# A change to a kernel

A Trainium2 kernel in raw Bass. Each change is traced through the code before it is run; then its result is given, and at the end why.

## The inputs

From the reference program:

~~~python
kernel_name = 'mk_gnn_preln_d2_gnn_r8_c65a3f'
~~~

The reference program's inputs, by name, type and shape:

~~~text
x: float32 [12500, 128]
src: int32 [212500]
dst: int32 [212500]
edge_attr_128: float32 [212500, 128]
L0_gnn_W: float32 [128, 128]
L0_gnn_a: float32 [4, 64]
L1_gnn_W_weight: float32 [384, 128]
L1_gnn_b_weight: float32 [128]
L1_gnn_W_gate: float32 [384, 128]
L1_gnn_b_gate: float32 [128]
~~~

## The kernel

This version passes the check below. Parts that the changes do not touch are left out, as marked.

~~~python
from contextlib import ExitStack
import concourse.bass as bass
from concourse import mybir
P = 128
F = 128
HEADS, HD = 4, 32
J = 8
GE = J * P
U = 4
V = 8
C = 4
PN = 128
# ... lines 13 to 16 left out
B = 32
# ... lines 18 to 20 left out
FAR = -8.0
H = P // 2
# ... lines 23 to 26 left out
AX = mybir.AxisListType
# ... lines 28 to 30 left out
def gnn_kernel(nc, x, src, dst, edge_attr, W, a, W_weight, b_weight, W_gate, b_gate, out):
    N, E = x.shape[0], src.shape[0]
    G = -(-E // (GE * U)) * U
    PAD = N + P
    PAD_SRC = -(-N // P) * P
    FULL, REST = E // GE, E % GE
# ... lines 37 to 41 left out
    GU, GV = G // U, G // V
    GC = G + U
# ... lines 44 to 49 left out
    with ExitStack() as ctx:
        def sb(name, shape, dt=F32):
            return ctx.enter_context(nc.sbuf_tensor(name, shape, dt))
        def sem(name):
            return ctx.enter_context(nc.semaphore(name))
        def sems(name, n):
            return [sem(f"{name}{i}") for i in range(n)]
# ... lines 57 to 60 left out
        x1 = dram("x1", [N + P, F])
# ... lines 62 to 64 left out
        table_a = dram("table_a", [N + P, 2 * F])
        table_b = dram("table_b", [N + P, 2 * F])
        parts = dram("parts", [(G + 1) * GE, YW])
        iota_n = sb("iota_n", [P, P])
        iota_p = sb("iota_p", [P, 1])
        iota_b = sb("iota_b", [P, 2, B, J], BF16)
        iota_m = sb("iota_m", [P, 4, B])
        place = sb("place", [P, KH])
        dump = sb("dump", [P, J])
# ... lines 74 to 80 stand in the diff
        zeros = sb("zeros", [P, 2 * F])
        masks = sb("masks", [P, B], I32)
        middle = sb("middle", [P, 1])
        eps = sb("eps", [P, 1])
        less_three = sb("less_three", [P, 1])
        tail = sb("tail", [P, 4, YW])
        w0 = sb("w0", [P, F])
        a_diag = sb("a_diag", [P, 2 * HEADS])
        w0t = sb("w0t", [P, TW + HEADS])
# ... lines 90 to 92 left out
        bias = sb("bias", [P, 2 * F])
# ... lines 94 to 97 left out
        pos = sb("pos", [P, GC, J])
        ends = sb("ends", [P, 4])
        base = sb("base", [P, G + 1])
# ... lines 101 to 105 left out
        win_i = sb("win_i", [P, G + 1], I32)
# ... lines 107 to 112 left out
        start_src = sb("start_src", [P, KH])
        win_src = sb("win_src", [P, KH])
        win_src_i = sb("win_src_i", [P, KH], I32)
# ... lines 116 to 126 stand in the diff
        std = sb("std", [P, XU, C])
        rstd = sb("rstd", [P, XU, C])
# ... lines 129 to 132 left out
        sd0 = sb("sd0", [P, XU, C, 3, HEADS], BF16)
        sd_rest = sb("sd_rest", [P, XU, C, HEADS])
# ... lines 135 to 147 left out
        lin = sb("lin", [P, J, HEADS])
        dst_score = sb("dst_score", [P, J, HEADS])
        to_edge = sb("to_edge", [P, 2, GE])
        to_node = sb("to_node", [P, 2, GE])
        msg = sb("msg", [P, 2, GE])
        x1w = sb("x1w", [P, F])
# ... lines 154 to 164 stand in the diff
        to_edge_b = to_edge[:, 0, :].bitcast(BF16)[:, 0:GE]
        ab = rows[:].rearrange("p s j f -> p s (j f)")[:, :, 0:2 * C * 2 * F].rearrange(
            "p s (h c f) -> p s h c f", h=2, c=C)
        flat_gat = gat[:].rearrange("p s f -> p (s f)")
        eat = flat_gat[:, 0:4 * 4 * P].rearrange("p (r h n) -> p r h n", r=2, h=2)
# ... lines 170 to 175 stand in the diff
        table_of = [h % 4 for h in range(2 * V)]
        near = hot[:, :, 0:J * H].rearrange("p s (a n u) -> p s a n u", a=2, n=H)
        iota_h = hot[:, 0, J * H:J * H + J // 2 * H].rearrange("p (n u) -> p n u", n=H)
        back = hot[:, 1, J * H:J * H + U * J].rearrange("p (s j) -> p s j", s=U)
        ids = t0[:].rearrange("p s c f -> p (s c f)")[:, 0:2 * GE].bitcast(I32).rearrange("p (c e) -> p c e", c=2)
        rel_rows = tail[:].rearrange("p c f -> p (c f)")[:, 0:GE].bitcast(BF16).rearrange("p (c e) -> p c e", c=2)
        def prep_int(k):
            return rows[:, k].rearrange("p j f -> p (j f)")[:, 0:2 * GE].bitcast(I32).rearrange(
# ... lines 184 to 192 left out
        consts, weights, w_ps, w_sb = sem("consts"), sem("weights"), sem("w_ps"), sem("w_sb")
        edges_in = sem("edges_in")
        prep_dve, prep_diag, prep_ps = sem("prep_dve"), sem("prep_diag"), sem("prep_ps")
        real_up, turned, idx_up = sem("real_up"), sem("turned"), sem("idx_up")
# ... lines 197 to 199 left out
        windows_known = sem("windows_known")
        tails = sem("tails")
        x_in = sems("x_in", XU)
        x_copied, t_stored = sem("x_copied"), sems("t_stored", XU)
        node_dve, node_var, node_std, node_xn = sem("node_dve"), sem("node_var"), sem("node_std"), sem("node_xn")
        node_rstd, node_scales, node_xd = sem("node_rstd"), sem("node_scales"), sem("node_xd")
        node_tp, node_ht, node_ps, half_up = sem("node_tp"), sem("node_ht"), sem("node_ps"), sem("half_up")
        node_out, scores_dve, scores_up = sem("node_out"), sem("scores_dve"), sem("scores_up")
        a_first, a_second, b_first, b_second = sem("a_first"), sem("a_second"), sem("b_first"), sem("b_second")
        nodes_done = sem("nodes_done")
        past_waits = sem("past_waits")
        pass_dve = sems("pass_dve", 3)
        pass_go, pass_done = sems("pass_go", 3), sems("pass_done", 3)
        rel_up, ids_in = sems("rel_up", 2), sem("ids_in")
        spread_up, to_edge_up = sems("spread_up", 2), sems("to_edge_up", 2)
        slot_up, msgs0, expanded = sem("slot_up"), sem("msgs0"), sem("expanded")
        gathered, sdw_in = sems("gathered", V), sems("sdw_in", U)
        dve0, to_node0 = sem("dve0"), sem("to_node0")
        acc_up, copied0 = sem("acc_up"), sem("copied0")
        x1_in, x1_st = sem("x1_in"), sem("x1_st")
# ... lines 220 to 227 stand in the diff
        placed = sems("placed", U)
        all_placed = sem("all_placed")
        rows_in, aw_in = sems("rows_in", U), sems("aw_in", U)
        back_up, near_up, to_node2, to_edge_ps, to_edge2 = sem("back_up"), sem("near_up"), sem("to_node2"), sem("to_edge_ps"), sem("to_edge2")
        z2_up, pre_up, acts, m_up = sem("z2_up"), sem("pre_up"), sem("acts"), sem("m_up")
        sum_up, copied2 = sem("sum_up"), sem("copied2")
        zeroed, added, sums_added = sem("zeroed"), sems("added", 4), sem("sums_added")
        both_in, out_st, both_added = sems("both_in", 6), sems("out_st", 6), sem("both_added")
        late_added = sem("late_added")
# ... lines 237 to 251 left out
        def sums_c(k):
            at = (to_node, to_edge, msg, xt, t0, hot)[k % 6]
            at = at[:].rearrange({3: "p a b -> p (a b)", 4: "p a b c -> p (a b c)"}[len(at.shape)])
            return (at.bitcast(F32) if k % 6 == 5 else at)[:, 0:LC]
        def sums_d(k):
            at = (srcf, dstf, src_i, pos, key, xn)[k % 6]
            at = at[:].rearrange({3: "p a b -> p (a b)", 4: "p a b c -> p (a b c)"}[len(at.shape)])
# ... lines 259 to 265 left out
        def _(sp):
# ... lines 267 to 377 left out
            with sp.Fori(0, passes2) as w:
                sp.wait_ge(pass_go[2], w + 1)
                sp.sem_inc(past_waits, 1)
                with sp.Fori(0, GU) as i:
                    for s in range(U):
                        sp.wait_ge(pre_up, 2 * (U * (w * GU + i) + s + 1))
                        load_rows(U * i + s, s)
                        for side in range(2):
                            first = sp.value_load(win_src_i[0:1, bass.ds(2 * (U * i + s) + side, 1)], min_val=0, max_val=N)
# ... lines 387 to 403 left out
        def _(pool):
            step = [0]
            def const(ins):
                step[0] += 1
                ins.then_inc(consts, 1)
                pool.wait_ge(consts, step[0])
# ... lines 410 to 425 left out
            const(nc.gpsimd.iota(dump_k[:], [[P, J]], base=G * GE - MIDDLE, channel_multiplier=1,
                                 allow_small_or_imprecise_dtypes=True))
            const(nc.gpsimd.iota(iota_m[:], [[0, 4], [1, B]], base=0, channel_multiplier=0,
                                 allow_small_or_imprecise_dtypes=True))
            const(nc.gpsimd.iota(iota_u, [[0, B], [1, J]], base=0, channel_multiplier=0,
                                 allow_small_or_imprecise_dtypes=True))
            const(nc.gpsimd.affine_select(out=ident[:], in_=ones[:], pattern=[[-1, P]], compare_op=ALU.is_equal,
                                          fill=0.0, base=0, channel_multiplier=1))
            const(nc.gpsimd.affine_select(out=before_3[:], in_=ones[0:B, :].rearrange("p (r n) -> p r n", r=4),
# ... lines 435 to 442 stand in the diff
            const(nc.gpsimd.memset(zeros[:], 0.0))
            for at, n, mask, less in ((0, B, LOW - 1, LOW // 2), (B, B, 0x3FFFF - (LOW - 1), MIDDLE), (2 * B, 2 * B, 0, 0)):
                const(nc.gpsimd.memset(masks[at:at + n, :], mask))
                const(nc.gpsimd.memset(middle[at:at + n, :], float(less)))
            const(nc.gpsimd.memset(tail[:], 0.0))
            const(nc.gpsimd.memset(tail[:, :, 2 * F:2 * F + 1], float(PAD_SRC)))
            const(nc.gpsimd.memset(dstf[:, G:GC, :], float(PAD)))
# ... lines 450 to 455 left out
            for s in range(XU):
                at = N + P // XU * s
                for table, empty, done in ((score_dst, zeros[:].bitcast(BF16)[0:P // XU, 0:3 * HEADS], t_stored),
                                           (table_b, zeros[0:P // XU, :], t_stored)):
                    pool.dma_start(table[at:at + P // XU, :], empty).then_inc(done[s], 16)
            pool.dma_start(table_a[N:N + P, :], zeros[:]).then_inc(tails, 16)
            pool.dma_start(x1[N:N + P, :], zeros[:, 0:F]).then_inc(tails, 16)
# ... lines 463 to 465 left out
            for k in range(4):
                at = E + k * per
# ... lines 468 to 538 left out
            with pool.Fori(0, passes2) as w:
                pool.wait_ge(pass_go[2], w + 1)
                pool.sem_inc(past_waits, 1)
                with pool.Fori(0, GV) as i:
                    turn = pool.snap(w * GV + i)
                    for s in range(V):
                        q = V * turn + s
                        first = [pool.value_load(win_src_i[0:1, bass.ds(2 * (V * i + s) + a, 1)], min_val=0, max_val=N)
# ... lines 547 to 559 left out
        def _(pe):
# ... lines 561 to 566 left out
            for k, (g0, n) in enumerate(CH):
                for s in range(2):
                    pe.wait_ge(real_up, 2 * k + s + 1)
                    for j in range(J):
                        mmi = pe.transpose(ps[:, 4 * k + 2 * s + j // 4, (j % 4) * P:(j % 4) * P + n],
# ... lines 572 to 574 left out
            def node_turned(layer, t, s):
# ... lines 576 to 580 left out
                for c in range(C):
                    mmi = pe.transpose(tp[:, c * PN:(c + 1) * PN], xn[0:PN, s, c, :], ident[0:PN, 0:PN])
                mmi.then_inc(node_tp, 1)
            def node_products(layer, t, s):
# ... lines 585 to 589 left out
                for c in range(C):
# ... lines 591 to 593 left out
                    mmi = pe.matmul(ps[0:PN, c, 0:width], ht[:, s % 2, c * PN:(c + 1) * PN], wt[:, 0:width],
                                    start=True, stop=True)
                    if layer == 1 and c % 2 == 1:
                        mmi.then_inc(half_up, 1)
                if layer == 0:
                    mmi.then_inc(node_ps, 1)
            def limits():
                pe.wait_ge(prep_diag, 1)
                for c in range(4):
                    mmi = pe.matmul(ps[:, 4 + c // 2, (c % 2) * P:(c % 2) * P + P], ones[:], diag[:, c, :],
                                    start=True, stop=True)
                mmi.then_inc(prep_ps, 1)
            def nodes(layer):
# ... lines 607 to 612 left out
                with pe.Fori(0, T // XU - (1 - layer)) as i:
                    for s in range(XU):
                        t = XU * (i + 1 - layer) + s
# ... lines 616 to 627 stand in the diff
            pe.matmul(ps[:, 0, :], zero_b[:, 0:P], zero_b[:, 0:2 * 2 * F], start=True, stop=False)
            with pe.Fori(0, GU) as i:
                for s in range(U):
                    pe.wait_ge(hist_hot, U * i + s + 1)
                    for h in range(2):
                        mmi = pe.matmul(ps[:, 0, 2 * F * h:2 * F * (h + 1)],
                                        hot_r[:, s, 0, B // 2 * h:B // 2 * (h + 1), :].rearrange("p b u -> p (b u)"),
                                        hot_r[:, s, 2].rearrange("p b u -> p (b u)"), start=False, stop=False,
                                        skip_group_check=True)
                    mmi.then_inc(hist_ps, 1)
            pe.matmul(ps[:, 0, :], zero_b[:, 0:P], zero_b[:, 0:2 * 2 * F], start=False, stop=True).then_inc(hist_ps, 1)
            pe.wait_ge(hist_up, 1)
            for h in range(2):
                mmi = pe.matmul(ps[:, 1, 0:B], same[:, h, :], hist[:, h, :], start=(h == 0), stop=(h == 1))
            mmi.then_inc(total_ps, 1)
            pe.wait_ge(first_up, 1)
            pe.matmul(ps[:, 0, 0:1], before_3[:].rearrange("p r n -> p (r n)"), total[0:B, 1, B - 1:B], start=True,
                      stop=True).then_inc(first_ps, 1)
            pe.wait_ge(counted_up, 1)
# ... lines 647 to 661 stand in the diff
                    mmi = pe.matmul(ps[:, 7, j * B:J * B], twice,
                                    hot_j[:, s, j, 2, :].unsqueeze(1).to_broadcast([P, J - j, B]),
                                    start=(j == 0), stop=(j == J - 1), skip_group_check=True)
                mmi.then_inc(counts_ps, 1)
            def sum_messages(s, q):
# ... lines 667 to 707 stand in the diff
                    turn = pe.snap(w * GU + i + 1)
                    for s in range(U):
                        by_dst_step(s, U * turn + s, i + 1, turn, w, False)
                q = w * G + G
# ... lines 712 to 724 stand in the diff
            def turn_edges(s, q, turn):
                pe.wait_ge(ea_in[s], 32 * (turn + 1))
                for h in range(2):
                    pe.wait_ge(ea_t, 2 * q + h + 1)
                    for j in range(4 * h, 4 * h + 4):
                        mmi = pe.transpose(ps[:, 2 + h, (j % 4) * P:(j % 4 + 1) * P],
                                           ea[:, s, j * F:(j + 1) * F], ident[:])
# ... lines 732 to 738 stand in the diff
                    pe.wait_ge(part_up, 4 * q + k + 1)
                    for j in range(2 * k, 2 * k + 2):
# ... lines 741 to 743 left out
                        mmi = pe.matmul(z, to_edge[:, s % 2, j * P:(j + 1) * P], nodes_w[:, s, :],
                                        start=False, stop=True)
                    mmi.then_inc(z1_up, 1)
# ... lines 747 to 753 stand in the diff
                    for s in range(U):
                        q = U * turn + s
                        turn_edges((s + 1) % U, q + 1, turn if s < U - 1 else turn + 1)
                        edge_products(s, q, q + w, i, turn)
                turn = pe.snap(w * GU + GU - 1)
# ... lines 759 to 764 left out
            def turn_over(s, q):
                pe.wait_ge(to_node2, q + 1)
                for u in range(J // 2):
                    mmi = pe.transpose(turned_near(s)[:, u * P:(u + 1) * P],
                                       near[:, s, :, :, u].rearrange("p a n -> p (a n)"), ident_b[:])
                mmi.then_inc(to_edge_ps, 1)
            def add_sources(s, q, turn):
                pe.wait_ge(to_edge2, q + 1)
                pe.wait_ge(aw_in[s], 32 * (turn + 1))
                for u in range(J // 2):
                    if u % 2 == 0:
                        pe.wait_ge(pre_up, 2 * (U - 1) + 2 * q + u // 2 + 1)
                    for a in range(2):
                        mmi = pe.matmul(ps[:, 4 + u // 2 * 2 + a, (u % 2) * 2 * F:(u % 2 + 1) * 2 * F],
# ... lines 779 to 782 left out
            def sum_rows(s, q):
# ... lines 784 to 786 left out
                for u in range(J // 2):
                    for a in range(2):
                        at = (u // 2 * 4 + 2 * a + u % 2) * F
                        mmi = pe.matmul(ps[a * H:(a + 1) * H, 2 + a, 0:F], by_src[:, s, u, a, :],
# ... lines 791 to 809 left out
        def _(act):
# ... lines 811 to 822 left out
            act.sem_inc(copied0, 2)
            act.sem_inc(node_xn, XU)
            act.sem_inc(copied2, 2)
            act.sem_inc(x1_st, 16)
            act.sem_inc(node_out, 1)
# ... lines 828 to 833 stand in the diff
                    for s, to in enumerate((srcf, dstf)):
                        act.wait_ge(turned, 2 * k + s + 1)
                        for h in range(2):
                            nc.scalar.activation(
                                to[:, g0:g0 + n, 4 * h:4 * h + 4].rearrange("p g j -> p j g"),
                                ps[:, 4 * k + 2 * s + h, :].rearrange("p (j g) -> p j g", j=4)[:, :, 0:n],
                                ACT.Copy).then_inc(idx_up, 1)
            def root(n, s):
                act.wait_ge(node_var, n + 1)
                nc.scalar.activation(std[0:PN, s, :], mv[0:PN, s, :, 1], ACT.Sqrt,
                                     bias=eps[0:PN, :]).then_inc(node_std, 1)
            def normalise(n, s):
                act.wait_ge(node_scales, n + 1)
                for c in range(C // 2, C):
                    ins = nc.scalar.activation(xn[0:PN, s, c, :], xt[0:PN, s, c, :], ACT.Identity,
                                               scale=rstd[0:PN, s, c:c + 1], bias=shifts[0:PN, s, c:c + 1])
                ins.then_inc(node_xn, 1)
            def turned_out(layer, t, s):
                act.wait_ge(node_tp, t + layer * T + 1)
                nc.scalar.activation(ht[:, s % 2], tp[:, 0:NT], ACT.Relu).then_inc(node_ht, 1)
# ... lines 854 to 867 left out
            def nodes(layer):
# ... lines 869 to 882 left out
                with act.Fori(0, T // XU - 1) as i:
# ... lines 884 to 888 left out
            nodes(0)
            act.wait_ge(x_copied, 16 * LAST)
# ... lines 891 to 919 stand in the diff
                for h in range(2):
                    act.wait_ge(ea_tp, 2 * q + h + 1)
                    nc.scalar.activation(eat[:, s % 2, h, :], ps[:, 2 + h, :], ACT.Copy).then_inc(ea_t, 1)
            def evict_rows(s, q, turn):
                act.wait_ge(placed[s], 16 * J * turn + 32)
                for k in range(4):
                    act.wait_ge(z1_up, 4 * U + 4 * q + k + 1)
                    nc.scalar.activation(rows[:, s, 2 * k:2 * k + 2, 0:2 * F],
                                         ps[:, 4 + k, :].rearrange("p (j f) -> p j f", j=2),
                                         ACT.Copy).then_inc(part_up, 1)
# ... lines 930 to 959 left out
            def count_back(s, g, round):
                act.wait_ge(rows_in[s], 16 * round + 16)
                for a in range(2):
                    ins = nc.scalar.activation(back[:, s, 4 * a:4 * a + 4],
# ... lines 964 to 1000 left out
            act.sem_inc(past_waits, 1)
# ... lines 1002 to 1007 left out
        @block.vector
        def _(dve):
# ... lines 1010 to 1015 stand in the diff
            dve.sem_inc(z2_up, 8)
            dve.sem_inc(m_up, 2)
# ... lines 1018 to 1024 left out
            def link(ins):
                step[0] += 1
                ins.then_inc(prep_dve, 1)
# ... lines 1028 to 1030 left out
            nc.vector.tensor_copy(w0t[:, F:TW + HEADS], ps[:, 1, 0:2 * HEADS]).then_inc(w_sb, 1)
            nc.vector.tensor_copy(bias[:], ps[:, 2, 0:2 * F]).then_inc(w_sb, 1)
# ... lines 1033 to 1068 left out
            def take_stats(layer, t, i, s):
                n = t + layer * T
                dve.wait_ge(x_in[s], 16 * (i + slot_rounds(s, layer) + 1))
                for c in range(C):
                    ins = nc.vector.bn_stats(stats[0:PN, s, c, :], xt[0:PN, s, c, :])
# ... lines 1074 to 1076 left out
                for c in range(C):
                    ins = nc.vector.bn_aggr(mv[0:PN, s, c, :], stats[0:PN, s, c, :])
# ... lines 1079 to 1139 left out
            def windows(phase, w, done):
                to, to_i, at, step = (win_src, win_src_i, start_src, H) if phase == 2 else (win, win_i, start, P)
                ops = 3 if phase == 2 else 7
                dve.wait_ge(pass_done[phase], done)
                nc.vector.tensor_scalar(to[:], at[:], float(N), None, ALU.min).then_inc(pass_dve[phase], 1)
                if phase < 2:
                    nc.vector.tensor_scalar(win_row[:], start_row[:], float(N), None, ALU.min).then_inc(
                        pass_dve[phase], 1)
                dve.wait_ge(pass_dve[phase], ops * w + (1 if phase == 2 else 2))
                nc.vector.tensor_copy(to_i[:], to[:]).then_inc(pass_dve[phase], 1)
                nc.vector.tensor_scalar(at[:], at[:], float(step), None, ALU.add).then_inc(pass_dve[phase], 1)
                if phase < 2:
                    nc.vector.tensor_scalar(start_row[:], start_row[:], float(step), None, ALU.add).then_inc(
                        pass_dve[phase], 1)
                    for c in range(2):
                        nc.vector.tensor_scalar(
                            rel_rows[:, c, :].rearrange("g (j p) -> g j p", j=J),
                            ids[:, c, :].rearrange("g (p j) -> g j p", j=J), win_row[:, c:c + 1], None,
                            ALU.subtract).then_inc(pass_dve[phase], 1)
                dve.wait_ge(pass_dve[phase], ops * w + ops)
                dve.sem_inc(pass_go[phase], 1)
            def relative(phase, of_edges, g, s):
                nc.vector.tensor_scalar(rel[:, s % U, :], of_edges, win[:, bass.ds(g, 1)], None, ALU.subtract).then_inc(
                    rel_up[phase], 1)
# ... lines 1164 to 1169 stand in the diff
                                               rel[:, s % U, :].unsqueeze(2).to_broadcast([P, J, P]), ALU.is_equal)
            def dst_of(g):
                return dstf[:, bass.ds(g, 1), :].rearrange("p g j -> p (g j)")
            def next_gather(s, g):
                nc.vector.tensor_copy(sidx[:, s, :], src_i[:, bass.ds(g, 1), :].rearrange(
# ... lines 1175 to 1212 left out
            at, d = 1, 1
            while d < B:
                link(nc.vector.tensor_copy(total[:, 3 - at, 0:d], total[:, at, 0:d]))
                link(nc.vector.tensor_tensor(total[:, 3 - at, d:B], total[:, at, d:B], total[:, at, 0:B - d], ALU.add))
                at, d = 3 - at, 2 * d
# ... lines 1218 to 1225 left out
            for r in range(4):
                ins = nc.vector.tensor_copy(ends_of[r * B:(r + 1) * B, :],
# ... lines 1228 to 1244 left out
            passes = dve.value_load(passes_i[0:1, 0, 2:3], min_val=1, max_val=WINDOWS)
            passes2 = dve.value_load(passes_i[0:1, 1, 2:3], min_val=1, max_val=2 * WINDOWS)
            link(nc.vector.tensor_copy(start[:], base[:]))
            dve.wait_ge(ids_in, 48)
            for c in range(2):
                link(nc.vector.tensor_reduce(base_row[:, c:c + 1], ids[:, c, :], AX.X, ALU.min))
            link(nc.vector.tensor_copy(start_row[:], base_row[:]))
# ... lines 1252 to 1261 stand in the diff
                nc.vector.tensor_tensor(run[:, 1:J + 1, :], ps[:, 7, 0:J * B].rearrange("p (j b) -> p j b", j=J),
                                        run[:, 0:1, :].to_broadcast([P, J, B]), ALU.add).then_inc(run_dve, 1)
                dve.wait_ge(run_dve, 3 * q + w + 2)
# ... lines 1265 to 1278 stand in the diff
                dve.wait_ge(dve0, 3 * q + 2)
                nc.vector.scalar_tensor_tensor(att, lin[:], SLOPE, lin[:], ALU.mult, ALU.max).then_inc(dve0, 1)
                dve.wait_ge(dve0, 3 * q + 3)
                nc.vector.tensor_tensor(
                    msg[:, s % 2, :].rearrange("p (j h d) -> p j h d", j=J, h=HEADS),
                    row[:, :, 0:F].rearrange("p j (h d) -> p j h d", h=HEADS),
                    att.unsqueeze(3).to_broadcast([P, J, HEADS, HD]), ALU.mult).then_inc(msgs0, 1)
# ... lines 1286 to 1315 stand in the diff
                windows(0, w, 2 * w + 1)
                nc.vector.tensor_copy(run[:, 0, :], run0[:]).then_inc(run_dve, 1)
                relative(0, dst_of(0), 0, 0)
                for v in range(V):
                    by_dst_step(v, w * G + v, v, w * GV, w, True)
                with dve.Fori(0, GV - 1) as i:
                    turn = dve.snap(w * GV + i + 1)
# ... lines 1323 to 1339 stand in the diff
            with dve.Fori(0, passes) as w:
                windows(1, w, w + 1)
                relative(1, dst_of(0), 0, 0)
                dve.wait_ge(spread_up[1], w * G + w + 1)
                by_node(to_edge[:, 0, :]).then_inc(to_edge_up[1], 1)
                dve.wait_ge(nodes_done, 2)
                with dve.Fori(0, GU) as i:
                    turn = dve.snap(w * GU + i)
                    for s in range(U):
# ... lines 1349 to 1351 left out
                        at = rel[:, s, :]
                        dve.wait_ge(rel_up[1], f + 1)
                        nc.vector.tensor_scalar(above[:], at, 0.0, None, ALU.is_ge).then_inc(dve1, 1)
                        dve.wait_ge(to_edge_up[1], f + 1)
                        nc.vector.tensor_tensor(shift[:], pos[:, bass.ds(g, 1), :].rearrange("p g j -> p (g j)"),
                                                dump_k[:], ALU.subtract).then_inc(dve1, 1)
# ... lines 1358 to 1436 left out
~~~

## The check

Each version is built for the chip and then run in the instruction-level simulator with its race detector on. The run must end, and the outputs must be finite and agree with the reference within bounds. A version can fail by a data race, a semaphore race, a deadlock, NaN or inf, wrong values, a read of memory that it has not written, or a refusal by the build. The simulator fills memory that was never written with NaN and refuses most reads of bytes that still belong to an earlier tile.

## Change 1, to the kernel above

~~~diff
--- before.py
+++ after.py
@@ -74,7 +74,7 @@
         dump_k = sb("dump_k", [P, J])
         ident = sb("ident", [P, P])
         ident_b = sb("ident_b", [P, P], BF16)
-        before_b = sb("before_b", [P, 4, P], BF16)
+        before_b = sb("before_b", [P, 3, P + B], BF16)
         before_3 = sb("before_3", [B, 4, B])
         ones = sb("ones", [P, P])
         ones_b = sb("ones_b", [P, B], BF16)
@@ -116,11 +116,9 @@
         run0 = sb("run0", [P, B], I32)
         run = sb("run", [P, J + 1, B], I32)
         run_parts = sb("run_parts", [P, J, B], I32)
-        digits = sb("digits", [P, 2, J, B], BF16)
         hot = sb("hot", [P, U, 4 * B * J], BF16)
-        hot_t = sb("hot_t", [P, 2, J, P], BF16)
-        earlier = sb("earlier", [P, J, P], BF16)
-        picked = sb("picked", [P, J, B])
+        hot_t = sb("hot_t", [P, 2, J, P + B], BF16)
+        picked = sb("picked", [P, 2, J, B + 1])
         xt = sb("xt", [P, XU, C, F])
         stats = sb("stats", [P, XU, C, 6])
         mv = sb("mv", [P, XU, C, 2])
@@ -154,11 +152,13 @@
         x1o = sb("x1o", [P, F])
         ps = ctx.enter_context(nc.psum_tensor("ps", [P, 8, 512], F32))
         spread = ps[:, 0:2, :]
-        iota_ps = ps[:, 5, 0:P]
-        iota_m_ps = ps[:, 5, P + J * HEADS:P + J * HEADS + 2 * B]
-        att = ps[:, 5, P:P + J * HEADS].rearrange("p (j h) -> p j h", j=J)
+        PLACES = (0, 3, 6, J)
+        sums_ps = ps[:, 1, 0:F]
+        scores_ps = ps[:, 1, F:F + J * 3 * HEADS]
+        iota_ps = ps[:, 6, 0:P]
+        iota_m_ps = ps[:, 6, P:P + 2 * B]
+        att = ps[:, 6, 2 * P:2 * P + J * HEADS].rearrange("p (j h) -> p j h", j=J)
         tp = ps[:, 6, :]
-        SCORES = F + J * B
         turned_b = ps[:, 2, :].bitcast(BF16).rearrange("p (j e) -> p j e", j=J)
         hot_r = hot[:].rearrange("p t (r b j) -> p t r b j", r=4, b=B)
         hot_j = hot[:].rearrange("p t (j r b) -> p t j r b", j=J, r=4)
@@ -170,6 +170,9 @@
         pre = flat_gat[:, 0:2 * J * 2 * F].rearrange("p (r j f) -> p r j f", r=2, j=J)
         sig = ea[:, 0:2, :].rearrange("p r (j f) -> p r j f", j=J)
         by_src = to_node[:].rearrange("p r n -> p (r n)").rearrange("p (s u a n) -> p s u a n", s=U, u=J // 2, a=2)
+        def match(b):
+            return ps[:, 3 + b, 0:(PLACES[b + 1] - PLACES[b]) * (P + B)].rearrange("p (j c) -> p j c", c=P + B)
+        earlier = xt[:].rearrange("p s c f -> p (s c f)").bitcast(BF16)[:, 0:2 * J * P].rearrange("p (r j n) -> p r j n", r=2, j=J)
         def fetched(v):
             return gat[:, v, :] if v < U else rows[:, v - U].rearrange("p j f -> p (j f)")[:, 0:J * TW]
         sums = [xn[:, k % XU, k // XU, :] for k in range(V)]
@@ -220,8 +223,7 @@
         hot_up, turned_ps, turned_sb = sem("hot_up"), sem("turned_ps"), sem("turned_sb")
         counts_ps = sem("counts_ps")
         run_dve, digits_up = sem("run_dve"), sem("digits_up")
-        equal_ps, earlier_up, places_ps, picked_up, pos_up = (
-            sem("equal_ps"), sem("earlier_up"), sem("places_ps"), sem("picked_up"), sem("pos_up"))
+        equal_ps, earlier_up, picked_up, pos_up = sem("equal_ps"), sem("earlier_up"), sem("picked_up"), sem("pos_up")
         ea_in, bw_in = sems("ea_in", U), sems("bw_in", U)
         ea_tp, ea_t, z1_up, part_up = sem("ea_tp"), sem("ea_t"), sem("z1_up"), sem("part_up")
         dve1, sidx_up = sem("dve1"), sem("sidx_up")
@@ -435,8 +437,8 @@
                                           pattern=[[0, 4], [1, B]], compare_op=ALU.is_gt, fill=0.0, base=0,
                                           channel_multiplier=-1))
             const(nc.gpsimd.memset(before_b[:], 0.0))
-            const(nc.gpsimd.affine_select(out=before_b[:], in_=before_b[:], pattern=[[0, 4], [1, P]],
-                                          compare_op=ALU.is_gt, fill=FAR, base=0, channel_multiplier=-1))
+            const(nc.gpsimd.affine_select(out=before_b[:, :, 0:P], in_=before_b[:, :, 0:P], pattern=[[0, 3], [-1, P]],
+                                          compare_op=ALU.is_gt, fill=FAR, base=0, channel_multiplier=1))
             for d in range(2):
                 const(nc.gpsimd.tensor_copy(iota_b[:, d], iota_n[:, 0:B].unsqueeze(2).to_broadcast([P, B, J])))
             const(nc.gpsimd.tensor_copy(ident_b[:], ident[:]))
@@ -616,12 +618,13 @@
                         node_turned(layer, t + 1, (s + 1) % XU)
                         node_products(layer, t, s)
                 node_products(layer, T - 1, 0)
-            def spread_rel(phase, i, s):
+            def spread_half(i, s, h, bank):
                 pick_row = ident_b[:, bass.ds(U // 2 * i + s // 2, 1)].to_broadcast([P, P])
-                for h in range(2):
-                    mmi = pe.matmul(spread[:, h, :], pick_row, rel_rows[:, s % 2, h * GE // 2:(h + 1) * GE // 2],
-                                    start=True, stop=True)
-                mmi.then_inc(spread_up[phase], 1)
+                return pe.matmul(spread[:, bank, :], pick_row, rel_rows[:, s % 2, h * GE // 2:(h + 1) * GE // 2],
+                                 start=True, stop=True)
+            def spread_rel(i, s):
+                spread_half(i, s, 0, 0)
+                spread_half(i, s, 1, 1).then_inc(spread_up[1], 1)
             nodes(0)
             pe.wait_ge(node_out, T + 1)
             zero_b = zeros[:].bitcast(BF16)
@@ -647,15 +650,9 @@
             pe.matmul(ps[:, 2, 0:KH], ones[:], counted[:, 1, :], start=True, stop=True).then_inc(counted_ps, 1)
             pe.wait_ge(windows_known, 2)
             passes = pe.value_load(passes_i[0:1, 0, 2:3], min_val=1, max_val=WINDOWS)
-            def find_places(s, q):
-                pe.wait_ge(earlier_up, 2 * q + 2)
-                for j in range(J):
-                    at = ps[:, 4, F + j * B:F + (j + 1) * B]
-                    pe.matmul(at, hot_t[:, s % 2, j, :], digits[:, s % 2, j, :], start=True, stop=False)
-                    mmi = pe.matmul(at, earlier[:, j, :], ones_b[:], start=False, stop=True)
-                mmi.then_inc(places_ps, 1)
             def turn_keys(s, q):
                 pe.wait_ge(hot_up, q + 1)
+                pe.wait_ge(turned_sb, 2 * q + 2)
                 for j in range(J):
                     twice = hot_j[:, s, j].rearrange("p r b -> p (r b)")
                     pe.transpose(turned_b[:, j, :], twice, ident_b[:]).then_inc(turned_ps, 1)
@@ -667,41 +664,43 @@
                 pe.wait_ge(to_node0, q + 1)
                 pe.wait_ge(copied0, q + 2)
                 pe.wait_ge(msgs0, q + 1)
-                out_ps = ps[:, 4, 0:F]
                 for j in range(J):
-                    mmi = pe.matmul(out_ps, to_node[:, s % 2, j * P:(j + 1) * P],
+                    mmi = pe.matmul(sums_ps, to_node[:, s % 2, j * P:(j + 1) * P],
                                     msg[:, s % 2, j * F:(j + 1) * F], start=(j == 0), stop=(j == J - 1))
                 mmi.then_inc(acc_up, 1)
             def match_keys(s, q):
-                pe.wait_ge(turned_sb, 2 * q + 2)
-                for h in range(2):
-                    pe.matmul(ps[:, 3 + 3 * h, :], ident_b[:], before_b[:].rearrange("p t n -> p (t n)"),
-                              start=True, stop=False, skip_group_check=True)
-                    for j in range(4 * h, 4 * h + 4):
-                        mmi = pe.matmul(ps[:, 3 + 3 * h, (j % 4) * P:(j % 4 + 1) * P], hot_t[:, s % 2, j, :],
-                                        hot_t[:, s % 2, j, :], start=False, stop=(j % 4 == 3), skip_group_check=True)
+                pe.wait_ge(turned_sb, 2 * q + 4)
+                pe.wait_ge(earlier_up, 3 * q + 3)
+                pe.wait_ge(picked_up, 2 * q + 2)
+                for b in range(3):
+                    of = range(PLACES[b], PLACES[b + 1])
+                    pe.matmul(match(b), ident_b[:], before_b[:, 0:len(of), :], start=True, stop=False,
+                              skip_group_check=True)
+                    for j in of:
+                        mmi = pe.matmul(match(b)[:, j - of[0], :], hot_t[:, s % 2, j, 0:P], hot_t[:, s % 2, j, :],
+                                        start=False, stop=(j == of[-1]), skip_group_check=True)
                     mmi.then_inc(equal_ps, 1)
             def by_dst_step(s, q, i, turn, w, first):
                 if s > 0 or not first:
                     pe.wait_ge(digits_up, q)
                     turn_keys((s - 1) % U, q - 1)
+                pe.wait_ge(to_edge_up[0], 2 * q + 1)
+                spread_half(i, s, 1, 0).then_inc(spread_up[0], 1)
+                if s > 0 or not first:
                     sum_messages((s - 1) % U, q - 1)
-                    if s > 1 or not first:
-                        pe.wait_ge(picked_up, q)
-                        find_places((s - 2) % U, q - 2)
-                pe.wait_ge(to_edge_up[0], q + 1)
+                if s > 1 or not first:
+                    match_keys((s - 2) % U, q - 2)
+                pe.wait_ge(to_edge_up[0], 2 * q + 2)
                 pe.wait_ge(sdw_in[s], 16 * (turn + 1))
                 for j in range(J):
-                    mmi = pe.matmul(ps[:, 4, SCORES + j * 3 * HEADS:SCORES + (j + 1) * 3 * HEADS],
+                    mmi = pe.matmul(scores_ps[:, j * 3 * HEADS:(j + 1) * 3 * HEADS],
                                     to_edge_b[:, j * P:(j + 1) * P], sdw[:, s, :], start=True, stop=True)
                 mmi.then_inc(expanded, 1)
-                spread_rel(0, i, s + 1)
-                if s > 0 or not first:
-                    match_keys((s - 1) % U, q - 1)
+                spread_half(i, s + 1, 0, 0).then_inc(spread_up[0], 1)
             with pe.Fori(0, passes) as w:
                 pe.wait_ge(pass_go[0], w + 1)
                 pe.sem_inc(past_waits, 1)
-                spread_rel(0, 0, 0)
+                spread_half(0, 0, 0, 0).then_inc(spread_up[0], 1)
                 for s in range(U):
                     by_dst_step(s, w * G + s, 0, w * GU, w, True)
                 with pe.Fori(0, GU - 1) as i:
@@ -712,13 +711,10 @@
                 pe.wait_ge(digits_up, q)
                 turn_keys(U - 1, q - 1)
                 sum_messages(U - 1, q - 1)
-                pe.wait_ge(picked_up, q)
-                find_places(U - 2, q - 2)
+                match_keys(U - 2, q - 2)
+                pe.wait_ge(digits_up, q + 1)
                 match_keys(U - 1, q - 1)
-                pe.wait_ge(digits_up, q + 1)
-                pe.wait_ge(picked_up, q + 1)
                 pe.wait_ge(copied0, q + 2)
-                find_places(U - 1, q - 1)
             nodes(1)
             pe.wait_ge(a_second, 2 * T + 2)
             pe.wait_ge(b_second, 2 * T + 2)
@@ -732,7 +728,7 @@
                     mmi.then_inc(ea_tp, 1)
             def edge_products(s, q, f, i, turn):
                 pe.wait_ge(to_edge_up[1], f + 1)
-                spread_rel(1, i, s + 1)
+                spread_rel(i, s + 1)
                 pe.wait_ge(bw_in[s], 16 * (turn + 1))
                 pe.wait_ge(ea_t, 2 * q + 4)
                 for k in range(4):
@@ -747,7 +743,7 @@
             with pe.Fori(0, passes) as w:
                 pe.wait_ge(pass_go[1], w + 1)
                 pe.sem_inc(past_waits, 1)
-                spread_rel(1, 0, 0)
+                spread_rel(0, 0)
                 turn_edges(0, w * G, w * GU)
                 with pe.Fori(0, GU - 1) as i:
                     turn = pe.snap(w * GU + i)
@@ -828,6 +824,8 @@
             act.sem_inc(a_second, 2)
             act.sem_inc(ea_t, 2)
             act.sem_inc(part_up, 4)
+            act.sem_inc(earlier_up, 3)
+            act.sem_inc(turned_sb, 2)
             act.wait_ge(consts, N_CONST)
             def ids_out():
                 for k, (g0, n) in enumerate(CH):
@@ -891,29 +889,41 @@
             act.wait_ge(nodes_done, 1)
             act.wait_ge(windows_known, 2)
             passes = act.value_load(passes_i[0:1, 0, 2:3], min_val=1, max_val=WINDOWS)
+            def count_earlier(s, q):
+                for b in range(3):
+                    act.wait_ge(equal_ps, 3 * q + b + 1)
+                    if b == 0:
+                        act.wait_ge(pos_up, q + 1)
+                    for j in range(PLACES[b], PLACES[b + 1]):
+                        ins = nc.scalar.activation(earlier[:, s % 2, j], match(b)[:, j - PLACES[b], 0:P], ACT.Relu,
+                                                   bias=less_three[:], accum_out=picked[:, s % 2, j, B:B + 1])
+                    ins.then_inc(earlier_up, 1)
+            def by_dst_step(s, q, g, first):
+                act.sem_inc(past_waits, 1)
+                start_node = act.value_load(win_i[0:1, bass.ds(g, 1)], min_val=0, max_val=N)
+                for h in range(2):
+                    act.wait_ge(turned_ps, 8 * q + 8)
+                    nc.scalar.activation(hot_t[:, s % 2, 4 * h:4 * h + 4, 0:P], turned_b[:, 4 * h:4 * h + 4, :],
+                                         ACT.Copy).then_inc(turned_sb, 1)
+                act.wait_ge(x1_st, 16 * (q + 1))
+                act.sem_inc(past_waits, 1)
+                act.dma_start(x1w[:], x1[bass.ds(start_node, P), :]).then_inc(x1_in, 16)
+                if s > 0 or not first:
+                    count_earlier((s - 1) % U, q - 1)
+                act.wait_ge(copied0, q + 3)
+                act.dma_start(x1[bass.ds(start_node, P), :], x1o[:]).then_inc(x1_st, 16)
             with act.Fori(0, passes) as w:
                 act.wait_ge(pass_go[0], w + 1)
                 act.sem_inc(past_waits, 1)
-                with act.Fori(0, GU) as i:
-                    turn = act.snap(w * GU + i)
+                for s in range(U):
+                    by_dst_step(s, w * G + s, s, True)
+                with act.Fori(0, GU - 1) as i:
+                    turn = act.snap(w * GU + i + 1)
                     for s in range(U):
-                        q = U * turn + s
-                        act.sem_inc(past_waits, 1)
-                        first = act.value_load(win_i[0:1, bass.ds(U * i + s, 1)], min_val=0, max_val=N)
-                        for h in range(2):
-                            act.wait_ge(turned_ps, 8 * q + 8)
-                            nc.scalar.activation(hot_t[:, s % 2, 4 * h:4 * h + 4, :], turned_b[:, 4 * h:4 * h + 4, :],
-                                                 ACT.Copy).then_inc(turned_sb, 1)
-                        act.wait_ge(x1_st, 16 * (q + 1))
-                        act.sem_inc(past_waits, 1)
-                        act.dma_start(x1w[:], x1[bass.ds(first, P), :]).then_inc(x1_in, 16)
-                        for h in range(2):
-                            act.wait_ge(equal_ps, 2 * q + h + 1)
-                            nc.scalar.activation(earlier[:, 4 * h:4 * h + 4, :].rearrange("p j e -> p (j e)"),
-                                                 ps[:, 3 + 3 * h, :], ACT.Relu, bias=less_three[:]).then_inc(earlier_up, 1)
-                        act.wait_ge(copied0, q + 3)
-                        act.dma_start(x1[bass.ds(first, P), :], x1o[:]).then_inc(x1_st, 16)
+                        by_dst_step(s, U * turn + s, U * i + U + s, False)
+                count_earlier(U - 1, w * G + G - 1)
                 act.wait_ge(x1_st, 16 * (w * G + G + 1))
+                act.wait_ge(earlier_up, 3 * (w * G + G) + 3)
                 act.sem_inc(pass_done[0], 1)
             nodes(1)
             def evict_turned(s, q):
@@ -1010,6 +1020,7 @@
             dve.sem_inc(expanded, U)
             dve.sem_inc(node_xd, XU)
             dve.sem_inc(picked_up, 2)
+            dve.sem_inc(pos_up, 2)
             dve.sem_inc(digits_up, 1)
             dve.sem_inc(z1_up, 4 * U)
             dve.sem_inc(pre_up, 2 * U)
@@ -1164,6 +1175,10 @@
             def by_node(to):
                 return nc.vector.tensor_scalar(to, spread.rearrange("p b n -> p (b n)"), iota_p[:],
                                                None, ALU.is_equal)
+            def half_by_node(q, w, h):
+                dve.wait_ge(spread_up[0], 2 * q + w + h + 1)
+                nc.vector.tensor_scalar(to_edge_b[:, h * GE // 2:(h + 1) * GE // 2], spread[:, 0, :], iota_p[:],
+                                        None, ALU.is_equal).then_inc(to_edge_up[0], 1)
             def by_edge(s, iota):
                 return nc.vector.tensor_tensor(to_node[:, s % 2, :].rearrange("p (j n) -> p j n", j=J),
                                                iota.unsqueeze(1).to_broadcast([P, J, P]),
@@ -1252,10 +1267,15 @@
             link(nc.vector.tensor_copy(iota_ps, iota_n[:]))
             link(nc.vector.tensor_copy(iota_m_ps, iota_m[:, 0:2].rearrange("p r n -> p (r n)")))
             def pick(s, q, g):
-                nc.vector.tensor_tensor(picked[:], ps[:, 4, F:F + J * B].rearrange("p (j b) -> p j b", j=J),
-                                        hot_j[:, s, :, 2, :], ALU.mult).then_inc(picked_up, 1)
-                dve.wait_ge(picked_up, q + 3)
-                nc.vector.tensor_reduce(pos[:, bass.ds(g, 1), :].rearrange("p g j -> p (g j)"), picked[:], AX.X,
+                dve.wait_ge(earlier_up, 3 * q + 6)
+                nc.vector.tensor_tensor(
+                    picked[:, s % 2, 0:6, 0:B].rearrange("p (b j) c -> p b j c", b=2),
+                    ps[:, 3:5, 0:3 * (P + B)].rearrange("p b (j c) -> p b j c", j=3)[:, :, :, P:P + B],
+                    hot_j[:, s, 0:6, 2, :].rearrange("p (b j) c -> p b j c", b=2), ALU.mult).then_inc(picked_up, 1)
+                nc.vector.tensor_tensor(picked[:, s % 2, 6:8, 0:B], match(2)[:, :, P:P + B], hot_j[:, s, 6:8, 2, :],
+                                        ALU.mult).then_inc(picked_up, 1)
+                dve.wait_ge(picked_up, 2 * q + 4)
+                nc.vector.tensor_reduce(pos[:, bass.ds(g, 1), :].rearrange("p g j -> p (g j)"), picked[:, s % 2], AX.X,
                                         ALU.add).then_inc(pos_up, 1)
             def split_run(s, q, w):
                 dve.wait_ge(run_dve, 3 * q + w + 1)
@@ -1265,14 +1285,14 @@
                 nc.vector.tensor_tensor(run_parts[:], run[:, 0:J, :], masks[:].unsqueeze(1).to_broadcast([P, J, B]),
                                         ALU.bitwise_and).then_inc(run_dve, 1)
                 dve.wait_ge(run_dve, 3 * q + w + 3)
-                nc.vector.tensor_scalar(digits[:, s % 2], run_parts[:], middle[:], None, ALU.subtract).then_inc(
+                nc.vector.tensor_scalar(hot_t[:, s % 2, :, P:P + B], run_parts[:], middle[:], None, ALU.subtract).then_inc(
                     digits_up, 1)
                 nc.vector.tensor_copy(run[:, 0, :], run[:, J, :]).then_inc(run_dve, 1)
             def messages(s, q, turn):
                 row = fetched(s).rearrange("p (j f) -> p j f", j=J)
                 dve.wait_ge(expanded, U + q + 1)
                 dve.wait_ge(gathered[s], 16 * J * (turn + 1))
-                nc.vector.tensor_reduce(dst_score[:], ps[:, 4, SCORES:SCORES + J * 3 * HEADS].rearrange(
+                nc.vector.tensor_reduce(dst_score[:], scores_ps.rearrange(
                     "p (j k h) -> p j h k", j=J, k=3), AX.X, ALU.add).then_inc(dve0, 1)
                 dve.wait_ge(dve0, 3 * q + 1)
                 nc.vector.tensor_tensor(lin[:], dst_score[:], row[:, :, F:TW], ALU.add).then_inc(dve0, 1)
@@ -1286,30 +1306,29 @@
             def add_sums(q):
                 dve.wait_ge(acc_up, q + 1)
                 dve.wait_ge(x1_in, 16 * (q + 1))
-                nc.vector.tensor_tensor(x1o[:], ps[:, 4, 0:F], x1w[:], ALU.add).then_inc(copied0, 1)
+                nc.vector.tensor_tensor(x1o[:], sums_ps, x1w[:], ALU.add).then_inc(copied0, 1)
             def by_dst_step(v, q, g, turn, w, first):
                 f = q + w
                 s = v % U
                 last = v > 0 or not first
+                if v > 2 or not first:
+                    pick((s - 3) % U, q - 3, g - 3)
                 if last:
                     messages((v - 1) % V, q - 1, turn if v > 0 else turn - 1)
                     dve.wait_ge(msgs0, q)
                     next_gather((v - 1) % V, g - 1 + V)
-                dve.wait_ge(spread_up[0], f + 1)
-                by_node(to_edge_b).then_inc(to_edge_up[0], 1)
+                half_by_node(q, w, 0)
                 relative(0, dst_of(g + 1), g + 1, s + 1)
                 if last:
                     dve.wait_ge(counts_ps, q)
                     split_run((s - 1) % U, q - 1, w)
+                half_by_node(q, w, 1)
                 one_hot(s, g).then_inc(hot_up, 1)
                 dve.wait_ge(rel_up[0], f + 1)
                 dve.wait_ge(copied0, q + 1)
                 by_edge(s, iota_ps).then_inc(to_node0, 1)
                 if last:
                     dve.wait_ge(expanded, U + q + 1)
-                if v > 1 or not first:
-                    dve.wait_ge(places_ps, q - 1)
-                    pick((s - 2) % U, q - 2, g - 2)
                 if last:
                     add_sums(q - 1)
             with dve.Fori(0, passes) as w:
@@ -1323,17 +1342,16 @@
                     for v in range(V):
                         by_dst_step(v, V * turn + v, V * i + V + v, turn, w, False)
                 q = w * G + G
+                pick(U - 3, q - 3, G - 3)
                 messages(V - 1, q - 1, w * GV + GV - 1)
                 dve.wait_ge(msgs0, q)
                 next_gather(V - 1, G - 1 + V)
                 dve.wait_ge(counts_ps, q)
                 split_run(U - 1, q - 1, w)
-                dve.wait_ge(places_ps, q - 1)
+                add_sums(q - 1)
                 pick(U - 2, q - 2, G - 2)
-                add_sums(q - 1)
-                dve.wait_ge(places_ps, q)
                 pick(U - 1, q - 1, G - 1)
-                dve.wait_ge(spread_up[0], (w + 1) * (G + 1))
+                dve.wait_ge(spread_up[0], (w + 1) * (2 * G + 1))
             nodes(1)
             link(nc.vector.tensor_copy(start[:], base[:]))
             link(nc.vector.tensor_copy(start_row[:], base_row[:]))
~~~

### Trace

1. Hunks in order.
- `before_b` becomes [P,3,P+B].
- `digits`, old `earlier` go; `hot_t` gains B columns, `picked` two slots and column B.
- PSUM: sums and scores to bank 1, iota and `att` to bank 6, `match(b)` in banks 3, 4, 5; `spread_half` uses bank 0 in phase 0.
- `earlier` becomes a view of `xt`; `places_ps` goes.
- The `affine_select` direction flips.
- PE: `find_places` goes, `match_keys` lags two steps, spreading goes by halves.
- ACT: `count_earlier` with `accum_out`, one step late; initial counts `earlier_up` 3, `turned_sb` 2.
- DVE: `pos_up` 2, `half_by_node`, `pick` lags three steps.

2. Arithmetic. Old `earlier[m,n]` was 1 for equal keys with n > m, summed over partitions by a matmul with ones. Now partition p keeps 0 where `p - n > 0`, else FAR, and sums over the free axis: the count of equal n below p. The match matrix is symmetric, so the count agrees. The extra B columns of `before_b` stay 0 from the memset; the moving operand's columns P to P+B hold the digits, so those outputs equal the old first `find_places` product. The count is added in `picked` column B instead of being added to every column before the one-hot mask; equal wherever hot row 2 has exactly one 1. The lines of `one_hot` are left out; a low-digit one-hot is what the old formula needs as well to give a position.

3. Shapes. `PLACES` is 0, 3, 6, 8: banks hold 3·160 = 480, 480 and 320 fp32, each within 512. The first matmul has start=True over the group's columns, the rest add to set bits, as the Trainium skill states for accumulation groups. `pick` reads `ps[:, 3:5, 0:480]` as [P,2,3,32], three free dims with one PSUM input; `hot_j[:, s, 0:6, 2, :]` and `picked` match. Three free dims are what the `msg` product is already written with. `accum_out` is [P,1] fp32 in SBUF and the reduce takes [P,8,33] to [P,8]. SBUF falls: −64 −1024 +1024 −2048 +1088 bytes.

4. Spread counts. Pass 0: the opening half gives `spread_up` 1, DVE waits 2·0+0+0+1 = 1, then `to_edge_up` 1 lets PE write half 1 into bank 0; DVE waits 2; `to_edge_up` 2 lets PE issue the next half 0. Pass w starts with w(2G+1) counts, and q = wG asks 2wG+w+1: the opening half. The last wait is (w+1)(2G+1), exact. Does `half_by_node(q)` overwrite `to_edge_b` under scores(q−1)? `messages` first waits `expanded` U+q, which closes it.

5. Bank 1 is shared: can DVE read sums while PE writes scores? PE at step q issues sums(q−1), then scores(q). DVE waits `expanded, U + q + 1` before `add_sums(q-1)`, so scores(q) are complete. The next write, sums(q), waits `copied0, q + 2`, which with 2 initial counts means `add_sums(q-1)` is done. The score read in `messages(q-1)` precedes `msgs0`, which sums(q−1) awaits. No overlap in bank 1.

6. Banks 3 to 5. `match_keys(q')` waits `earlier_up` 3q'+3 (initial 3, so counts 0..q'−1) and `picked_up` 2q'+2 (picks 0..q'−1). ACT reads bank b after `equal_ps` 3q'+b+1. `pick(q')` waits `earlier_up` 3q'+6, all three ACT groups of q'. At q'=0: 3, 2; ACT 1, 2, 3; pick 6. One accessor at a time per bank.

7. `hot_t`. Does `split_run(q-1)` overwrite digits still read by match(q−3)? DVE began the step with `pick(q-3)`, whose wait follows ACT's wait on `equal_ps` of q−3: ordered. ACT's turned(q) against match(q−2): `count_earlier(q-2)` ran in ACT's step q−1. For reads, match(q−2) has `turned_sb` 2(q−2)+4, so turned(q−2) is done, and `digits_up` ≥ q from `turn_keys(q-1)`, so split(q−2) is done. The tail waits `digits_up, q + 1` before the last match.

8. `picked` and `earlier`. `count_earlier(q')` waits `pos_up` q'+1; with 2 initial, picks 0..q'−2 have reduced, freeing that parity. The reduce waits `picked_up` 2q+4 = 2 + 2(q+1). Writes of `earlier` are ordered with older ones through `equal_ps`, since match(q') waited for counts up to q'−1. Nothing reads this view; it is only a destination.

9. Does the `xt` alias collide with the node layers? Before pass 0 ACT waits `x_copied`, `nodes_done` 1 and `windows_known`. After it, ACT waits `earlier_up` 3(wG+G)+3 before `pass_done[0]`. The loads of `xt` for layer 1 are in left-out lines; they need the finished x1. Whether they go by `pass_done` or `x1_st` is not visible; the last x1 store can finish before the last count, so only the former closes this. Size: `sums` indexes 8 slots of `xn` with XU·C, so XU ≥ 2 and 2048 bf16 fit.

10. Deadlock, middle step q. DVE pick(q−3) needs count(q−3), ACT step q−2; that needs match(q−3), PE step q−1; that needs count(q−4), ACT step q−3, and pick(q−4), DVE step q−1. ACT's step q−3 store needs `add_sums(q-3)`, DVE step q−2, needing scores(q−2), PE step q−2, whose match(q−4) needs pick(q−5), at the start of DVE step q−2. All point backwards. Within a step: `turn_keys(q-1)` precedes half 1(q), and DVE's `split_run(q-1)` precedes its half 1 wait, in agreement. First steps: `turn_keys(0)` finds `digits_up` 1 and `turned_sb` 2 from the initial counts; match(0) starts at PE step 2, pick(0) at DVE step 3.

11. Tail. DVE pick(q−3) releases match(q−2); messages, split and add_sums go on; ACT counts q−2 in its last step, stores after `add_sums(q-1)`, then counts q−1. PE's match(q−1) needs pick(q−2) and `digits_up` q+1, both issued before pick(q−1) on DVE. It ends. PE then enters `nodes(1)`, which writes banks 0 to 3 and 6 only from normalised rows that DVE and ACT prepare after DVE's last pick.

12. `turn_keys`: bank 2 is guarded by the new `turned_sb` 2q+2 (turned(q−1) done), bank 7 by `digits_up`. Bank 6 in phase 0 is touched by DVE only; the layer-0 use of `tp` ended before PE's histogram. Phase 1 writes banks 4 to 7, so iota in bank 5 could not have served beyond pass 0 either. `hot[s]` is rewritten at step q after pick(q−4), at step q−1.

13. Weighing. No printed line shows a fault. The riskiest new access is `earlier` over `xt`, closed on ACT's side by `act.wait_ge(earlier_up, 3 * (w * G + G) + 3)` before `pass_done[0]`; the load side is unseen, as are any other waits on `pos_up`. Forecast: it should run and agree with the reference; a race on `xt` is the remaining risk.

Verdict before the run: it passes the check (chance of passing: 77 in 100).

### Result

The version passed the check. It also gave the right result on a Trainium2 chip.

## Why change 1 passed

A near version failed with a data race:

~~~text
PsumBankConflict: PSUM bank conflict (core 0): PE WRITE(ps) and the earlier Activation READ(ps) both use PSUM bank 2, partitions 0-31, and nothing orders them: the earlier instruction is Activation instruction #202 and engine PE is only synchronized with Activation instructions through #200.
Prior Instruction I-4493 : ACT Activation wait:S[turned_ps]>=R[Activation_tmp_4488] out=[dt.bfloat16@hot_t_set+640:[[2560, 128], [160, 4], [1, 128]]] in=[dt.bfloat16@ps_set+2560:[[8192, 128], [1, 512]], 0, 1, 0] func=ActivationFunctionType.Copy  update:S[turned_sb]++1
[cut]
~~~

From that version to this one:

~~~diff
--- before.py
+++ after.py
@@ -653,4 +653,5 @@
             def turn_keys(s, q):
                 pe.wait_ge(hot_up, q + 1)
+                pe.wait_ge(turned_sb, 2 * q + 2)
                 for j in range(J):
                     twice = hot_j[:, s, j].rearrange("p r b -> p (r b)")
@@ -669,5 +670,5 @@
                 mmi.then_inc(acc_up, 1)
             def match_keys(s, q):
-                pe.wait_ge(turned_sb, 2 * q + 2)
+                pe.wait_ge(turned_sb, 2 * q + 4)
                 pe.wait_ge(earlier_up, 3 * q + 3)
                 pe.wait_ge(picked_up, 2 * q + 2)
@@ -825,4 +826,5 @@
             act.sem_inc(part_up, 4)
             act.sem_inc(earlier_up, 3)
+            act.sem_inc(turned_sb, 2)
             act.wait_ge(consts, N_CONST)
             def ids_out():
@@ -922,4 +924,5 @@
                 count_earlier(U - 1, w * G + G - 1)
                 act.wait_ge(x1_st, 16 * (w * G + G + 1))
+                act.wait_ge(earlier_up, 3 * (w * G + G) + 3)
                 act.sem_inc(pass_done[0], 1)
             nodes(1)
~~~

The place where the near version broke is bank 2. `turned_b` has one slot there, ACT copies it to `hot_t` in two halves, and the next `turn_keys` writes it again. Before the change, `match_keys((s - 1) % U, q - 1)` ended each PE step and waited for both halves, so the next step's transposes were ordered. The change moves matching to q − 2, after the next `turn_keys`, and that order goes with it.

The near version kept its only `turned_sb` wait in `match_keys`. Its message names ACT's Copy from `ps_set+2560`, the second half of bank 2, into `hot_t_set+640`, the second half of slot 0 (4 · 160). The unnamed PE write is likely a transpose of the following `turn_keys`; a pass ends on the odd slot, so this was not its last copy.

In this version `pe.wait_ge(turned_sb, 2 * q + 2)` stands in `turn_keys`. With two initial counts it means that copies 0 to q − 1 are complete, while `match_keys` asks 2q + 4 for its own. For q = 0 the thresholds are 2 and 4. The diff's last hunk, the `earlier_up` wait before `pass_done[0]`, orders the last count's writes to `earlier`; the message says nothing of it.

The deciding rule is the PSUM page's: two engines must not access one bank and quadrant at once. The message reports that missing order; the code supplies it. The chip also gave the right result here; the near version on a chip is not run.

The trace in hindsight. Step 12 decided it: `turned_sb` 2q+2 means "turned(q−1) done", which is exact with the initial 2. It gave this half a line and step 13 ranked the `xt` view higher, but the near run shows bank 2 as a place that did break.

A side remark of step 12, "could not have served beyond pass 0 either", holds only if "pass 0" is read as phase 0, not as w = 0: the phase 0 loop over `passes` finishes before phase 1, so the old bank 5 constants served every pass of phase 0.

Counts in steps 3 to 8 recount correctly. Steps 2, 9 and 11 rested partly on left-out lines: `one_hot`, the layer 1 loads and the node waits. The pass settles the doubt about the `xt` loads for the simulated run; the chip gave the right result as well.

To carry over. When a consumer on PE is moved one step later, check whether its wait also protected the single PSUM bank that PE rewrites in between, and recount the thresholds with the initial increments.
